# A change to a kernel

A Trainium2 kernel in raw Bass. Each change is traced through the code before it is run; then its result is given, and at the end why.

## The inputs

From the reference program:

~~~python
kernel_name = 'mk_prb_d2_jaxref_r4_9a1ab1'
~~~

The reference program's inputs, by name, type and shape:

~~~text
L0_attn_x: float32 [4, 1024, 256]
L0_attn_Wq: float32 [256, 256]
L0_attn_Wk: float32 [256, 256]
L0_attn_Wv: float32 [256, 256]
L0_ffn_Wr: float32 [256, 8]
L0_ffn_br: float32 [8]
L0_ffn_W1: float32 [8, 256, 1024]
L0_ffn_b1: float32 [8, 1024]
L0_ffn_W2: float32 [8, 1024, 256]
L0_ffn_b2: float32 [8, 256]
L1_attn_W_qkv: float32 [256, 768]
L1_attn_W_out: float32 [256, 256]
L1_ffn_W_r: float32 [256, 256]
L1_ffn_W_k: float32 [256, 256]
L1_ffn_W_v: float32 [256, 256]
L1_ffn_mu_r: float32 [256]
L1_ffn_mu_k: float32 [256]
~~~

## The kernel

This version passes the check below. Parts that the changes do not touch are left out, as marked.

~~~python
from contextlib import ExitStack
import concourse.bass as bass
from concourse import mybir
F32 = mybir.dt.float32
F32R = mybir.dt.float32r
BF16 = mybir.dt.bfloat16
I32 = mybir.dt.int32
U32 = mybir.dt.uint32
ALU = mybir.AluOpType
ACT = mybir.ActivationFunctionType
X = mybir.AxisListType.X
ds = bass.ds
P = 128
EPS = 1e-5
MASKED = -1e30
def hold(eng, semaphore, value, passed):
    eng.wait_ge(semaphore, value)
    eng.sem_inc(passed, 1)
class Shapes:
    def __init__(self, x, W1):
        self.B, self.T, self.D = x.shape
        self.E, _, self.H = W1.shape
# ... lines 23 to 26 left out
        self.NT = self.N // P
        self.K = 2
        self.SIZES = (4 * P, 2 * P, P)
        self.TURN = (0, 2, 1)
        blocks = (self.K * self.N + self.E * (P - 1)) // P
        fours = (blocks - 3 * self.E) // 4
        twos = self.E + 1
        self.COUNTS = (fours, twos, blocks - 4 * fours - 2 * twos)
# ... lines 35 to 40 stand in the diff
def constants(nc, s):
    ctx = s.ctx
    def sb(name, shape, dt=F32):
        return ctx.enter_context(nc.sbuf_tensor(name, shape, dt))
    s.x_acc = sb("x_acc", [P, s.NT * s.D])
    s.ident = sb("ident", [P, P])
    s.ident_b, s.above = sb("ident_b", [P, P], BF16), sb("above", [P, P], BF16)
# ... lines 48 to 53 stand in the diff
    s.eps = sb("eps", [P, 1])
    s.raw = sb("raw", [P, (s.DC * s.H + s.HC * s.D)])
    s.rows = sb("rows", [P, 2, 2, s.D])
    s.shared = sb("shared", [P, 2, 8 * s.D])
    s.wqkv = s.shared[:, 0, 0:s.DC * 3 * s.D].rearrange("p (c e) -> p c e", c=s.DC)
    s.wraw = s.shared[:, 1, 0:3 * s.DC * s.D].rearrange("p (n c e) -> p n c e", n=3, c=s.DC)
# ... lines 60 to 66 stand in the diff
    s.projecting = [ctx.enter_context(nc.semaphore(n)) for n in (
        "xh_ready", "xl_ready", "proj_mm", "proj_hi", "proj_lo")]
    s.attending = [ctx.enter_context(nc.semaphore(n)) for n in (
        "score_mm", "max_done", "prob_ready", "prob_turned", "pT_hi", "pT_lo", "pv_mm", "inv_done", "attended")]
    s.ps = ctx.enter_context(nc.psum_tensor("ps", [P, 8, 512], F32))
STEPS = ((7,), (6,), (5,), (4,), (3, 0), (2, 1))
def blocks_of(a):
    return sum(i + 1 for i in STEPS[a])
def rows_of(a):
    first = 0
# ... lines 77 to 89 stand in the diff
        slot = s.slots[:, s.K * t + k:s.K * t + k + 1]
        pool.indirect_dma_start(out=s.picked_rows[:, i, k, :], out_offset=None, in_=expert_out,
                                in_offset=bass.IndirectOffsetOnAxis(ap=slot, axis=0)).then_inc(s.gathered[i], 16)
def load_weights(sp, s, W1, W2, e, raw, loaded):
    n = s.DC * s.H
    sp.dma_start(raw[:, 0:n].rearrange("p (c h) -> p c h", c=s.DC),
# ... lines 96 to 102 stand in the diff
        def sb(name, shape, dt=F32):
            return ctx.enter_context(nc.sbuf_tensor(name, shape, dt))
        def sem(name):
            return ctx.enter_context(nc.semaphore(name))
        xnT_early = sb("xnT_early", [P, DC, (B - 1) * T])
# ... lines 108 to 122 left out
        lgT = sb("lgT", [P, 2, TQ])
        stats, mv = sb("stats", [P, NT, 6]), sb("mv", [P, NT, 2])
        std, rstd = sb("std", [P, NT]), sb("rstd", [P, NT])
# ... lines 126 to 132 stand in the diff
            "blocks", "rest_of_blocks", "ones_row", "running"))
        size_ends = sb("size_ends", [P, 3, E + 1])
        size_tiles = sb("size_tiles", [P, 3, E])
        start1, end1, end2, start2, step2, start3, step3 = (sb(n, [P, E]) for n in (
            "start1", "end1", "end2", "start2", "step2", "start3", "step3"))
        blocks_int = sb("blocks_int", [P, E], I32)
# ... lines 139 to 150 stand in the diff
            "w_turned", "wqkT_ready", "folded", "ah_ready", "al_ready"))
        b1_turned, b1_ready = sem("b1_turned"), sem("b1_ready")
        stats_done, mv_done, std_done, rstd_done, xn_ready = (sem(n) for n in (
            "stats_done", "mv_done", "std_done", "rstd_done", "xn_ready"))
        xn_stored = [sem(f"xn_stored{u}") for u in range(2)]
        turned, xnT_ready, lgT_mm, lgT_ready, lg_turned, lg_ready = (sem(n) for n in (
            "turned", "xnT_ready", "lgT_mm", "lgT_ready", "lg_turned", "lg_ready"))
# ... lines 158 to 165 stand in the diff
            return s.x_acc[:, ds(t * D, D)]
        def xnT(b, c, at):
            return s.xnT_last[:, c, at] if b == B - 1 else xnT_early[:, c, b * T + at.start:b * T + at.stop]
        def sequences(eng, body):
            for b in range(B - 1):
                body(b, b == 0, b == B - 2)
        NS = len(STEPS)
        NZ = DC * (T // 512)
        NPROJ = NZ + BT // 2
        def bank_of(n):
# ... lines 176 to 181 stand in the diff
            xv = x.rearrange("b (i p) d -> b p i d", p=P)
            for n, (b, tiles) in enumerate(UNITS):
                sp.dma_start(s.x_acc[:, tiles[0] * D:(tiles[-1] + 1) * D].rearrange("p (i d) -> p i d", d=D),
                             xv[b][:, tiles[0] - b * BT:tiles[-1] + 1 - b * BT]).then_inc(x_loaded[n], 16)
                if n == 1:
                    sp.wait_ge(padded, 2)
                    sp.dma_start(wr[:, :, 0:E], Wr.rearrange("(c p) e -> p c e", p=P)).then_inc(small_loaded, 16)
                    for q in range(P // Q):
                        sp.dma_start(brc[q * Q:q * Q + E, :], br.rearrange("(e a) -> e a", a=1)
                                     ).then_inc(small_loaded, 16)
                    sp.dma_start(b1r[:, :], b1.rearrange("e (c p) -> (e c) p", p=P)).then_inc(small_loaded, 16)
                if n == 2:
                    for m, w in enumerate((Wq, Wk, Wv)):
                        sp.dma_start(w3[:, m], w.rearrange("(c p) e -> p c e", p=P)).then_inc(w_loaded, 16)
            for b in range(B):
# ... lines 197 to 225 stand in the diff
            pool.memset(earlier[:, :], 1.0).then_inc(const_ready, 1)
            pool.memset(ones[:, :], 1.0).then_inc(const_ready, 1)
            pool.memset(s.eps[:, :], EPS).then_inc(const_ready, 1)
            pool.iota(tile_no[:, :], [[1, max(s.COUNTS)]], base=0, channel_multiplier=0,
                      allow_small_or_imprecise_dtypes=True).then_inc(const_ready, 1)
            pool.iota(rank8[:, :], [[-1, E]], base=E, channel_multiplier=0,
                      allow_small_or_imprecise_dtypes=True).then_inc(const_ready, 1)
            pool.wait_ge(const_ready, 8)
            for m in (s.ident, ident_b):
                pool.affine_select(out=m[:, :], in_=m[:, :], compare_op=ALU.not_equal, fill=1.0, base=0,
                                   pattern=[[-1, P]], channel_multiplier=1).then_inc(const_ready, 1)
            pool.affine_select(out=above[:, :], in_=above[:, :], compare_op=ALU.is_ge, fill=MASKED, base=0,
                               pattern=[[-1, P]], channel_multiplier=1).then_inc(const_ready, 1)
            pool.affine_select(out=earlier[:, :], in_=earlier[:, :], compare_op=ALU.is_gt, fill=0.0, base=0,
                               pattern=[[1, P]], channel_multiplier=-1).then_inc(const_ready, 1)
# ... lines 241 to 256 stand in the diff
            pe.wait_ge(small_loaded, 16 * (2 + P // Q))
            pe.transpose(ps[:, 7, 0:E * s.HC], b1r[:, :], s.ident[0:E * s.HC, 0:E * s.HC]).then_inc(b1_turned, 1)
# ... lines 259 to 316 left out
            def project(b, results):
                for n in results:
                    if n >= 4:
                        pe.wait_ge(proj_lo, NPROJ * b + n - 3)
                    bank = ps[:, bank_of(n), :]
# ... lines 322 to 341 left out
            pe.matmul(ps[:, 6, 0:NT * E], ones[:, :], R[6], start=True, stop=True).then_inc(counted, 1)
            def attend(b, first, last):
                def scores(a):
                    if a < 2:
                        pe.wait_ge(proj_lo, NPROJ * b + NZ + 1 + 2 * a)
                    for q, i, _ in rows_of(a):
                        L = (i + 1) * P
                        for h in range((L + 511) // 512):
                            w = min(512, L - 512 * h)
                            bank = ps[:, 2 * (a % 2) + q + h, 0:w]
# ... lines 352 to 355 left out
                        mm = pe.matmul(bank[:, w - P:w], ident_b[:, :], above[:, :], start=False, stop=True,
                                       skip_group_check=True)
                    mm.then_inc(score_mm, 1)
                def turn(a):
# ... lines 360 to 362 left out
                    for q, i, first_block in rows_of(a):
                        for j in range(i + 1):
                            n = first_block + j
# ... lines 366 to 376 stand in the diff
                            mm = three(ps[:, 6 + a % 2, q * D:(q + 1) * D], pTh[:, a % 2, n], pTl[:, a % 2, n],
                                       vh[:, j, :], vl[:, j, :], j == 0, j == i)
# ... lines 379 to 402 left out
        def _(act):
            act.wait_ge(const_ready, 12)
# ... lines 405 to 409 left out
            def turned_out(b):
                for q in range(4):
                    act.wait_ge(turned, 4 * b + q + 1)
                    at = slice(q // 2 * 512, (q // 2 + 1) * 512)
                    act.activation(xnT(b, q % 2, at), ps[:, q, :], ACT.Copy).then_inc(xnT_ready, 1)
# ... lines 415 to 428 left out
            act.activation(s.b1T[:, :], ps[:, 7, 0:E * s.HC], ACT.Copy).then_inc(b1_ready, 1)
# ... lines 430 to 434 left out
            act.activation(wh[:, :, :], w3[:, 2], ACT.Copy).then_inc(wh_ready, 1)
# ... lines 436 to 441 left out
            act.activation(xh[:, 0], xnT_early[:, :, 0:T], ACT.Copy).then_inc(xh_ready, 1)
# ... lines 443 to 466 left out
            def attend(b, first, last):
# ... lines 468 to 474 left out
                def turned_hi(a):
                    act.wait_ge(prob_turned, NS * b + a + 1)
                    act.wait_ge(attended, NS * b + a + 1)
# ... lines 478 to 488 stand in the diff
                        act.activation(xh[:, (b + 1) % 2], xnT_early[:, :, (b + 1) * T:(b + 2) * T], ACT.Copy
                                       ).then_inc(xh_ready, 1)
                if not last:
                    project_hi(b + 1, range(NPROJ - 1))
            sequences(act, attend)
        @block.vector
        def _(dve):
            V = nc.vector
            dve.sem_inc(attended, 2)
            dve.wait_ge(const_ready, 12)
# ... lines 499 to 507 left out
            def normalize(n):
# ... lines 509 to 513 left out
                if b >= 2:
                    dve.wait_ge(turned, 4 * (b - 1))
                    dve.wait_ge(xn_stored[b % 2], 16)
# ... lines 517 to 525 left out
            for n in range(2, len(UNITS)):
                if n + 1 < len(UNITS):
                    statistics(n + 1)
                if n == len(UNITS) - 1:
# ... lines 530 to 533 left out
                    V.scalar_tensor_tensor(al[:, :, :], ps[:, 7, :].rearrange("p (c d) -> p c d", c=DC), D ** -0.5,
                                           ah[:, :, :].bitcast(F32), ALU.mult, ALU.subtract).then_inc(al_ready, 1)
                normalize(n)
            steps = [0]
            def then(op):
                steps[0] += 1
                op.then_inc(step, 1)
                dve.wait_ge(step, steps[0])
# ... lines 542 to 557 left out
            dve.wait_ge(lg_ready, B)
            dve.wait_ge(turned, 4 * B)
            for u in range(2):
                dve.wait_ge(xn_stored[u], 16 * (B // 2))
# ... lines 562 to 578 left out
            V.tensor_tensor(R[6], R[3], R[4], ALU.add).then_inc(picked, 1)
# ... lines 580 to 623 left out
            def place_experts():
                sizes, firsts = s.SIZES, s.FIRST_ROW
# ... lines 626 to 636 left out
            def compare_ranks():
# ... lines 638 to 641 left out
                then(V.tensor_tensor(R[11], R[11], per_expert(step3[:, :]), ALU.mult))
            def rows_of_tokens():
                then(V.tensor_tensor(R[7], R[7], per_expert(start1[:, :]), ALU.add))
                then(V.tensor_tensor(R[7], R[7], R[10], ALU.add))
                then(V.tensor_tensor(R[7], R[7], R[11], ALU.add))
            def place_tokens(k):
                sv = s.slots[:, :].rearrange("p (t k) -> p t k", k=K)
# ... lines 649 to 654 stand in the diff
                    op = V.tensor_tensor(cmp[:, at:at + count, :],
                                         tile_no[:, 0:count].unsqueeze(2).to_broadcast([P, count, E - 1]),
                                         size_ends[:, n, 1:E].unsqueeze(1).to_broadcast([P, count, E - 1]), ALU.is_ge)
                then(op)
                then(V.tensor_reduce(cnt[:, :], cmp[:, :, :], X, ALU.add))
                V.tensor_copy(s.tile_expert[:, 0:MT], cnt[:, :]).then_inc(routed, 1)
            def attend(b, first, last):
# ... lines 662 to 673 left out
                def add_attention(a):
                    for q, i, _ in rows_of(a):
                        op = V.reciprocal(row_inv[:, i:i + 1], row_sum[:, i:i + 1])
# ... lines 677 to 682 stand in the diff
                    op.then_inc(attended, 1)
                def next_keys_lo(c):
                    dve.wait_ge(xh_ready, b + 2)
# ... lines 686 to 690 left out
                for a in range(NS):
# ... lines 692 to 695 left out
                    if first and a == 1:
                        count_twos_and_ones()
                    if first and a == 2:
                        compare_ranks()
                    if first and a == 3:
                        place_tokens(0)
# ... lines 702 to 707 stand in the diff
                    if 0 < a < NS - 1:
                        add_attention(a - 1)
                    if first and a == 0:
                        count_fours()
                    if first and a == 1:
# ... lines 713 to 718 stand in the diff
                    project_lo(b + 1, range(NZ))
                add_attention(NS - 2)
                add_attention(NS - 1)
                if not last:
                    project_lo(b + 1, range(NZ, NPROJ - 1))
            sequences(dve, attend)
class ExpertTile:
    LEAD = 2
    def __init__(self, s, place, lead=None):
        self.s, self.place, self.lead = s, place, lead
        units = [max(4, s.HC * z // 512) for z in s.SIZES]
        if lead is not None:
            self.kind, self.j, self.of_kind = 0, lead, lead
            self.unit, self.parity = lead * units[0], lead % 2
            self.pairs_before, self.big_before = lead // 2, lead // 2
        else:
            pair, n = place
            turn, self.kind = n // 3, s.TURN[n % 3]
            turns = 2 * pair + turn
            self.j = self.LEAD + 6 * pair + n
            self.of_kind = turns + (self.LEAD if self.kind == 0 else 0)
            before = turn * sum(units) + sum(units[k] for k in s.TURN[:n % 3])
            self.unit = self.LEAD * units[0] + 2 * sum(units) * pair + before
            self.parity = n % 2
            self.pairs_before = 1 + 3 * pair + n // 2
            self.big_before = 1 + pair
        assert all(u % 4 == 0 for u in units)
        self.size, self.units = s.SIZES[self.kind], units[self.kind]
        self.parts, self.chunks = self.size // P, s.HC // self.units
# ... lines 748 to 753 stand in the diff
        return isinstance(self.j, int) and self.j == self.s.MT - 1
    def following(self):
        if self.lead == 0:
            return ExpertTile(self.s, None, 1)
        if self.lead == 1:
# ... lines 759 to 764 stand in the diff
    for lead in range(ExpertTile.LEAD):
        body(ExpertTile(s, None, lead))
    rounds = s.COUNTS[2]
    with eng.Fori(0, rounds // 2) as pair:
        for n in range(6):
# ... lines 770 to 776 stand in the diff
    with ExitStack() as ctx:
        def sb(name, shape, dt=F32):
            return ctx.enter_context(nc.sbuf_tensor(name, shape, dt))
        def sem(name):
            return ctx.enter_context(nc.semaphore(name))
# ... lines 782 to 791 left out
        passed = sem("passed")
        b2_loaded = [sem(f"b2_loaded{u}") for u in range(2)]
        w1_loaded = [s.raw_loaded[0], sem("w1_loaded_odd")]
        w2_loaded = [s.raw_loaded[1], sem("w2_loaded_odd")]
        y_stored = [sem(f"y_stored{u}") for u in range(2)]
        last_stored = sem("last_stored")
        w1_hi, w1_lo, w2_hi, w2_lo = sem("w1_hi"), sem("w1_lo"), sem("w2_hi"), sem("w2_lo")
# ... lines 799 to 806 stand in the diff
        def y_part(part):
            return ps[:, 4 + part % 2, part // 2 * D:(part // 2 + 1) * D]
        block = ctx.enter_context(nc.Block())
        @block.sync
        def _(sp):
# ... lines 812 to 820 stand in the diff
                    load_weights(sp, s, W1, W2, e, raw[tile.parity],
                                 (w1_loaded[tile.parity], w2_loaded[tile.parity]))
                if tile.lead is None:
                    sp.wait_ge(y_done, tile.j - 1)
                sp.dma_start(b2row[:, tile.parity, :], b2[ds(e, 1), :].rearrange("e d -> (e d)").partition_broadcast(P)
                             ).then_inc(b2_loaded[tile.parity], 16)
                if tile.lead == 1:
                    sp.dma_start(s.wqkv, W_qkv.rearrange("(c p) e -> p c e", p=P)).then_inc(s.later_loaded, 16)
# ... lines 829 to 831 left out
                if tile.is_last():
                    sp.wait_ge(y_done, MT)
                    sp.dma_start(expert_out[ds(tile.row, tile.size), :].rearrange("(s p) d -> p s d", p=P),
                                 y[:, tile.parity, 0:tile.parts]).then_inc(last_stored, 16)
                    sp.wait_ge(last_stored, 16)
# ... lines 837 to 848 stand in the diff
        def _(pe):
            def three(out, ah, al, bh, bl, start, stop):
                pe.matmul(out, ah, bh, start=start, stop=False, skip_group_check=True)
# ... lines 852 to 864 stand in the diff
                for n in range(tile.chunks):
                    k = w * tile.chunks + n
                    if k % 2 == 0:
                        pe.wait_ge(w1_lo, NQ * tile.j + k // 2 + 1)
                    ws = slice(k * P, (k + 1) * P)
                    for c in range(DC):
                        mm = three(ps[:, w % 4, n * tile.size:(n + 1) * tile.size],
# ... lines 872 to 874 left out
            def down(tile, w):
                if w == 0 and not tile.is_first():
                    pe.wait_ge(y_done, tile.j)
                u, slot = tile.parity, w % 4
# ... lines 879 to 904 left out
        def _(act):
            def split(tile, q):
                cols = slice(q * H // NQ, (q + 1) * H // NQ)
                u = tile.parity
                if q == 0:
                    act.wait_ge(w1_loaded[u], 16 * tile.pairs_before + 16)
                act.activation(w1h[:, u, :, cols], w1raw[u][:, :, cols], ACT.Copy).then_inc(w1_hi, 1)
            def turned_hi(tile):
                act.wait_ge(rows_turned, tile.j + 1)
                act.activation(xTh[:, :, 0:tile.size], turned_rows(tile), ACT.Copy).then_inc(xT_hi, 1)
            first = ExpertTile(s, None, 0)
# ... lines 916 to 919 left out
            def body(tile):
                e = tile.expert(act)
                for w in range(tile.units):
                    at, slot = w % 2, w % 4
# ... lines 924 to 932 left out
                    act.activation(hh[:, slot, 0:tile.width], h32[:, at, 0:tile.width], ACT.Copy).then_inc(h_hi, 1)
                    if tile.is_last():
                        continue
                    later = tile.following()
# ... lines 937 to 947 left out
        def _(dve):
# ... lines 949 to 955 left out
            def split2(tile, q):
                ks = slice(2 * q, 2 * q + 2)
                u = tile.parity
                if q == 0:
                    dve.wait_ge(w2_loaded[u], 16 * tile.pairs_before + 16)
# ... lines 961 to 968 left out
            first = ExpertTile(s, None, 0)
# ... lines 970 to 973 left out
            def add_bias(tile):
                dve.wait_ge(down_mm, tile.j + 1)
                dve.wait_ge(b2_loaded[tile.parity], 16 * tile.pairs_before + 16)
                if tile.lead is None:
                    dve.wait_ge(y_stored[tile.parity], 16 * tile.pairs_before)
# ... lines 979 to 984 left out
            def body(tile):
                big = tile.units == 8
                later = None if tile.is_last() else tile.following()
                for w in range(tile.units):
                    slot = w % 4
# ... lines 990 to 1015 left out
def combine_and_layer1(nc, s, expert_out, W_out, mu_r, mu_k, rope_cos, rope_sin, out):
    B, BT, D, DC, T, K = s.B, s.BT, s.D, s.DC, s.T, s.K
# ... lines 1018 to 1022 left out
    ps = s.ps
    with ExitStack() as ctx:
        def sb(name, shape, dt=F32):
            return ctx.enter_context(nc.sbuf_tensor(name, shape, dt))
        def sem(name):
            return ctx.enter_context(nc.semaphore(name))
# ... lines 1029 to 1034 left out
        with ExitStack() as attention_only:
            def parts(name, shape):
                return [attention_only.enter_context(nc.sbuf_tensor(name + half, shape, F32R)) for half in "hl"]
# ... lines 1038 to 1061 left out
        loaded, const_ready, weights_turned, weights_ready, passed = (sem(n) for n in (
            "loaded", "const_ready1", "weights_turned", "weights_ready", "passed1"))
        first_added, combined = sem("first_added"), sem("combined")
        stats_done, mv_done, std_done, rstd_done, shift_done, xn_ready = (sem(n) for n in (
            "stats_done1", "mv_done1", "std_done1", "rstd_done1", "shift_done1", "xn_ready1"))
        turned, xnT_ready, mu_ready = sem("turned1"), sem("xnT_ready1"), sem("mu_ready")
        k_scaled, r_scaled, k_mixed, r_mixed = sem("k_scaled"), sem("r_scaled"), sem("k_mixed"), sem("r_mixed")
        qkv_mm, qkv_out, rotated, straight_done, summed, clipped, exp_done, feat_done = (sem(n) for n in (
            "qkv_mm", "qkv_out", "rotated", "straight_done", "summed", "clipped", "exp_done1", "feat_done"))
        k_mm, k_out, squared, r_mm, gate_ready = (sem(n) for n in ("k_mm", "k_out", "squared", "r_mm", "gate_ready"))
        qT_mm, qT_ready, kv_mm, kv_ready, v_mm, gated = (sem(n) for n in (
            "qT_mm", "qT_ready", "kv_mm", "kv_ready", "v_mm", "gated"))
        nd_mm, den_clipped, den_inv, att_ready, att_turned, oT_ready = (sem(n) for n in (
            "nd_mm", "den_clipped", "den_inv", "att_ready", "att_turned", "oT_ready"))
        wh_ready, wl_ready, xh_ready, xl_ready = (sem(n) for n in ("wh_ready1", "wl_ready1", "xh_ready1", "xl_ready1"))
        out_mm, out_added, final, stored = (sem(n) for n in ("out_mm", "out_added", "final", "stored"))
        gate_added, last_final = sem("gate_added"), sem("last_final")
# ... lines 1079 to 1091 left out
        def turns(b, u):
            i, size, count = units(b)[u]
# ... lines 1094 to 1098 left out
        NS = len(STEPS)
# ... lines 1100 to 1112 left out
        block = ctx.enter_context(nc.Block())
        @block.sync
        def _(sp):
# ... lines 1116 to 1131 left out
            sp.wait_ge(stored, 16 * (B - 1 + NG))
        @block.gpsimd
        def _(pool):
# ... lines 1135 to 1144 left out
            pool.memset(same_head[:, :], 1.0).then_inc(const_ready, 1)
            pool.memset(xnT[:, :, 0:1], 0.0).then_inc(const_ready, 1)
            pool.memset(v1[:, :, :, P:P + 1], 1.0).then_inc(const_ready, 1)
# ... lines 1148 to 1176 left out
        def _(pe):
# ... lines 1178 to 1184 left out
            def turn(b, u):
                i, size, count = units(b)[u]
# ... lines 1187 to 1209 left out
            def project(results):
                for n in results:
                    if n >= 4:
                        pe.wait_ge(proj_lo, PROJECTED + n - 3)
                    bank = ps[:, bank_of(n), :]
# ... lines 1215 to 1228 left out
            def scores(a):
                if a < 2:
                    pe.wait_ge(proj_lo, PROJECTED + NZ + 1 + 2 * a)
                for q, i, _ in rows_of(a):
                    L = (i + 1) * P
                    for h in range((L + 511) // 512):
                        w = min(512, L - 512 * h)
                        bank, ks = ps[:, 2 * (a % 2) + q + h, 0:w], slice(512 * h, 512 * h + w)
# ... lines 1237 to 1239 left out
                    mm = pe.matmul(bank[:, w - P:w], s.ident_b[:, :], s.above[:, :], start=False, stop=True,
                                   skip_group_check=True)
# ... lines 1242 to 1382 left out
        def _(act):
            def deviation(b, u):
                i, size, count = units(b)[u]
# ... lines 1386 to 1388 left out
            def normalized(b, u):
                i, size, count = units(b)[u]
                act.wait_ge(shift_done, count)
                for k in range(i, i + size):
                    op = act.activation(xn[:, k, :], x_tile(b * BT + k), ACT.Identity, bias=shift[:, k:k + 1],
                                        scale=rstd[:, k:k + 1])
# ... lines 1395 to 1435 left out
            act.activation(wqkvh[:, :, :], s.wqkv, ACT.Copy).then_inc(wh_ready, 1)
# ... lines 1437 to 1450 left out
            act.wait_ge(const_ready, 3)
# ... lines 1452 to 1454 left out
            def body(b, first, last):
                def features(n):
                    two = feat[:, 2 * n:2 * n + 2, :]
                    act.wait_ge(summed, NG * b + n + 1 + 2)
                    act.activation(two, straight[:, n % 2], ACT.Relu, scale=-1.0).then_inc(clipped, 1)
                    act.wait_ge(clipped, NG * b + n + 1)
                    act.activation(two, two, ACT.Exp, scale=-1.0).then_inc(exp_done, 1)
# ... lines 1462 to 1464 left out
                for n in range(NG):
                    act.wait_ge(qkv_mm, NG * b + n + 1)
                    act.wait_ge(summed, NG * b + n + 1)
                    for j in range(2):
                        bank = ps[:, (4 + 3 * n + j) % 8, :]
# ... lines 1470 to 1498 left out
                for n in range(4):
                    act.wait_ge(qT_mm, 4 * b + n + 1)
                    h, c = n // 2, n % 2
                    act.activation(qT[:, c, h * HB:(h + 1) * HB], ps[:, n, :], ACT.Copy).then_inc(qT_ready, 1)
# ... lines 1503 to 1506 left out
                for m in range(4):
                    h, c = m // 2, m % 2
                    act.wait_ge(att_turned, 4 * b + m + 1)
                    act.activation(oT[:, c, h * HB:(h + 1) * HB], ps[:, 2 + c, :], ACT.Copy).then_inc(oT_ready, 1)
# ... lines 1511 to 1516 left out
        def _(dve):
# ... lines 1518 to 1525 left out
            def add_rows(b, u, k):
                start, size, count = units(b)[u]
                for i in range(start, start + size):
                    t = b * BT + i
                    if k == 0:
                        dve.wait_ge(s.gathered[i], 16 * K * (b + 1))
# ... lines 1532 to 1538 left out
            def measure(b, u):
                start, size, count = units(b)[u]
# ... lines 1541 to 1552 left out
            def scales(b, u):
                i, size, count = units(b)[u]
# ... lines 1555 to 1625 left out
            def body(b, first, last):
# ... lines 1627 to 1632 left out
                def turn_by_position(n):
# ... lines 1634 to 1637 left out
                    V.tensor_tensor(a.rearrange("p j (h f) -> p j h f", f=HD),
                                    qk[:, n % 2].rearrange("p j (h f) -> p j h f", f=HD),
                                    cos[:, 2 * n:2 * n + 2, :].unsqueeze(2).to_broadcast([P, 2, 2 * D // HD, HD]),
                                    ALU.mult).then_inc(straight_done, 1)
# ... lines 1642 to 1651 left out
                    V.tensor_tensor(a, a, rot[:, n % 2], ALU.add).then_inc(summed, 1)
                def feature(n):
                    dve.wait_ge(exp_done, NG * b + n + 1)
                    two = feat[:, 2 * n:2 * n + 2, :]
                    V.scalar_tensor_tensor(two, straight[:, n % 2], 0.0, two, ALU.max, ALU.add).then_inc(feat_done, 1)
# ... lines 1657 to 1663 left out
                def apply_gate(n):
                    dve.wait_ge(v_mm, NG * b + n + 1)
                    at = gate[:, 2 * n:2 * n + 2, :]
                    V.tensor_tensor(at, pair_of_tiles(ps[:, (6 + n) % 8, :]), at, ALU.mult).then_inc(gated, 1)
# ... lines 1668 to 1702 left out
                for n in range(NG):
# ... lines 1704 to 1708 left out
                    V.tensor_tensor(x_tile(b * BT + 2 * n, 2), x_tile(b * BT + 2 * n, 2), ps[:, 4 + n, :], ALU.add
                                    ).then_inc(last_final if last else out_added, 1)
# ... lines 1711 to 1713 left out
            V.tensor_scalar(rest_of_mu[:, :, :], mu[:, :, :], -1.0, 1.0, ALU.mult, ALU.add).then_inc(mu_ready, 1)
            dve.wait_ge(mu_ready, 1)
            dve.wait_ge(const_ready, 6)
            sequences(dve, body)
# ... lines 1718 to 1733 stand in the diff
        "L0_ffn_W2", "L0_ffn_b2", "L1_attn_W_qkv", "L1_attn_W_out", "L1_ffn_W_r", "L1_ffn_W_k", "L1_ffn_W_v",
        "L1_ffn_mu_r", "L1_ffn_mu_k"]
_HEADS, _ROPE_BASE = 16, 500000.0
# ... lines 1737 to 1744 left out
def kernel(**inputs):
# ... lines 1746 to 1749 left out
    _, T, D = inputs["L0_attn_x"].shape
# ... lines 1751 to 1760 left out
~~~

## The check

Each version is built for the chip and then run in the instruction-level simulator with its race detector on. The run must end, and the outputs must be finite and agree with the reference within bounds. A version can fail by a data race, a semaphore race, a deadlock, NaN or inf, wrong values, a read of memory that it has not written, or a refusal by the build. The simulator fills memory that was never written with NaN and refuses most reads of bytes that still belong to an earlier tile.

## Change 1, to the kernel above

~~~diff
--- before.py
+++ after.py
@@ -35,6 +35,7 @@
         self.FIRST_ROW = (0, fours * 4 * P, (fours * 4 + twos * 2) * P)
         self.FIRST_TILE = (0, fours, fours + twos)
         self.MT = sum(self.COUNTS)
+        self.NB = blocks
         self.ROWS = blocks * P
         assert self.DC == 2 and self.B == 4 and self.HC == 8
         assert self.COUNTS[0] == self.COUNTS[1] + 2 and self.COUNTS[1] == self.COUNTS[2] == 9
@@ -48,6 +49,7 @@
     s.xnT_last = sb("xnT_last", [P, s.DC, s.T])
     s.folded = sb("folded", [P, 4, s.DC, s.D], F32R)
     s.slots = sb("slots", [P, s.NT * s.K], U32)
+    s.row_tokens = sb("row_tokens", [P, s.NB], U32)
     s.gates = sb("gates", [P, s.NT * s.K])
     s.tile_expert = sb("tile_expert", [P, s.MT + 1], I32)
     s.b1T = sb("b1T", [P, s.E * s.HC])
@@ -60,7 +62,6 @@
     s.rows_beyond = s.shared[:, :, 6 * s.D:].rearrange("p u (s d) -> p u s d", d=s.D)
     s.picked_rows = s.raw[:, 0:s.BT * s.K * s.D].rearrange("p (i k d) -> p i k d", i=s.BT, k=s.K)
     s.rows_loaded = [ctx.enter_context(nc.semaphore(f"rows_loaded{u}")) for u in range(2)]
-    s.beyond_loaded = [ctx.enter_context(nc.semaphore(f"beyond_loaded{u}")) for u in range(2)]
     s.later_loaded = ctx.enter_context(nc.semaphore("later_loaded"))
     s.gathered = [ctx.enter_context(nc.semaphore(f"gathered{u}")) for u in range(s.BT)]
     s.raw_loaded = [ctx.enter_context(nc.semaphore(f"raw_loaded{n}")) for n in range(2)]
@@ -77,13 +78,14 @@
     for q, i in enumerate(STEPS[a]):
         yield q, i, first
         first += i + 1
-def load_rows_of_tile(sp, s, dispatched, row, size, u):
-    near = min(size, 2 * P)
-    sp.dma_start(s.rows[:, u, 0:near // P], dispatched[ds(row, near), :].rearrange("(s p) d -> p s d", p=P)
-                 ).then_inc(s.rows_loaded[u], 16)
-    if size > near:
-        sp.dma_start(s.rows_beyond[:, u], dispatched[ds(row + near, near), :].rearrange("(s p) d -> p s d", p=P)
-                     ).then_inc(s.beyond_loaded[u], 16)
+def rows_part(s, tile, part):
+    return s.rows[:, tile.parity, part] if part < 2 else s.rows_beyond[:, tile.parity, part - 2]
+def fetch_rows(pool, s, xn_rows, tile):
+    for part in range(tile.parts):
+        token = s.row_tokens[:, ds(tile.block + part, 1)]
+        pool.indirect_dma_start(out=rows_part(s, tile, part), out_offset=None, in_=xn_rows,
+                                in_offset=bass.IndirectOffsetOnAxis(ap=token, axis=0)
+                                ).then_inc(s.rows_loaded[tile.parity], 16)
 def gather(pool, s, expert_out, b, i):
     t = b * s.BT + i
     for k in range(s.K):
@@ -96,7 +98,7 @@
                  W1.rearrange("e (c p) h -> e p c h", p=P)[e]).then_inc(loaded[0], 16)
     sp.dma_start(raw[:, n:].rearrange("p (k d) -> p k d", k=s.HC),
                  W2.rearrange("e (k p) d -> e p k d", p=P)[e]).then_inc(loaded[1], 16)
-def norm_route_attend(nc, s, x, Wq, Wk, Wv, Wr, br, b1, W1, W2, xn_rows, dispatched):
+def norm_route_attend(nc, s, x, Wq, Wk, Wv, Wr, br, b1, W1, W2, xn_rows):
     B, BT, NT, D, DC, E, K, T, MT = s.B, s.BT, s.NT, s.D, s.DC, s.E, s.K, s.T, s.MT
     ps = s.ps
     with ExitStack() as ctx:
@@ -126,7 +128,7 @@
         unused = sb("unused_root", [P, 1])
         b1r = sb("b1r", [E * s.HC, P])
         rest = s.shared[:, 0, 3 * DC * D:]
-        logits, zero = rest[:, 0:NT * E], rest[:, NT * E:NT * E + D]
+        logits = rest[:, 0:NT * E]
         R = [s.raw[:, n * NT * E:(n + 1) * NT * E].rearrange("p (t e) -> p t e", e=E) for n in range(12)]
         col = sb("col", [P, 8, NT])
         blocks, rest_of_blocks, ones_row, running = (sb(n, [P, E]) for n in (
@@ -139,12 +141,22 @@
         rank8, tile_no = sb("rank8", [P, E]), sb("tile_no", [P, max(s.COUNTS)])
         cmp = s.raw[:, 12 * NT * E:12 * NT * E + MT * (E - 1)].rearrange("p (j e) -> p j e", e=E - 1)
         cnt = sb("cnt", [P, MT])
-        xrow = s.rows[:, :, :, :].rearrange("p u s d -> p (u s) d")
+        NB, GROUP = s.NB, 8
+        number_b, token_in_tile = sb("number_b", [P, P], BF16), sb("token_in_tile", [P, 1])
+        tile_of_slot, block_of_slot, row_in_block = (sb(n, [P, NT * K], BF16) for n in (
+            "tile_of_slot", "block_of_slot", "row_in_block"))
+        part_of_slot = sb("part_of_slot", [P, NT * K], I32)
+        is_row, is_block = sb("is_row", [P, GROUP, P], BF16), sb("is_block", [P, GROUP, NB], BF16)
+        token_parts = sb("token_parts", [P, GROUP, 2, NB], BF16)
+        token_sums, token_no = rest[:, NT * E:NT * E + 2 * NB], rest[:, NT * E + 2 * NB:NT * E + 3 * NB]
+        number, tile_of_slot_f = token_sums[:, 0:P], token_no[:, 0:NT * K]
         UNITS = [(0, range(0, BT // 2)), (0, range(BT // 2, BT))] + [
             (b, range(b * BT, (b + 1) * BT)) for b in range(1, B)]
         x_loaded = [sem(f"x_loaded{n}") for n in range(len(UNITS))]
         w_loaded, small_loaded = sem("w_loaded"), sem("small_loaded")
-        const_ready, zero_ready, zero_filled = sem("const_ready"), sem("zero_ready"), sem("zero_filled")
+        const_ready, numbers_ready = sem("const_ready"), sem("numbers_ready")
+        block_found, tiles_scaled, tokens_scaled, table_mm, table_added, tabled = (sem(n) for n in (
+            "block_found", "tiles_scaled", "tokens_scaled", "table_mm", "table_added", "tabled"))
         padded = sem("padded")
         wh_ready, wl_ready = sem("wh_ready"), sem("wl_ready")
         w_turned, wqkT_ready, folded, ah_ready, al_ready = (sem(n) for n in (
@@ -158,8 +170,6 @@
         step = sem("step")
         centered, exp_done, picked, counted, routed = (sem(n) for n in (
             "centered", "exp_done", "picked", "counted", "routed"))
-        row_loaded = [sem(f"row_loaded{u}") for u in range(4)]
-        scattered = [sem(f"scattered{u}") for u in range(4)]
         xh_ready, xl_ready, proj_mm, proj_hi, proj_lo = s.projecting
         score_mm, max_done, prob_ready, prob_turned, pT_hi, pT_lo, pv_mm, inv_done, attended = s.attending
         def x_tile(t):
@@ -176,6 +186,8 @@
             return 7 if n == NPROJ - 1 else (1, 3, 2, 0)[n % 4]
         def score_columns(a, q, i):
             return ps[:, 2 * (a % 2):2 * (a % 2) + 2, :].rearrange("p h k -> p (h k)")[:, 512 * q:512 * q + (i + 1) * P]
+        def found_in(bank):
+            return ps[:, bank, D:D + 2 * NB]
         block = ctx.enter_context(nc.Block())
         @block.sync
         def _(sp):
@@ -197,29 +209,15 @@
                 sp.wait_ge(xn_ready, b + 2)
                 sp.dma_start(xn_rows.rearrange("(b i p) d -> b p i d", b=B, p=P)[b], xn[:, b % 2]
                              ).then_inc(xn_stored[b % 2], 16)
-            sp.wait_ge(zero_ready, 1)
-            nz = s.ROWS // P
-            sp.dma_start(dispatched.rearrange("(p n) d -> p n d", p=P),
-                         zero[:, :].unsqueeze(1).to_broadcast([P, nz, D])).then_inc(zero_filled, 16)
             for u in range(2):
                 sp.wait_ge(xn_stored[u], 16 * (B // 2))
-            def load_rows(t, u):
-                sp.dma_start(xrow[:, u], xn_rows[t * P:(t + 1) * P, :]).then_inc(row_loaded[u], 16)
-            for t in range(NT):
-                if t >= 4:
-                    sp.wait_ge(scattered[t % 4], 16 * K * (t // 4))
-                load_rows(t, t % 4)
             sp.wait_ge(routed, 1)
             e = sp.value_load(s.tile_expert[0:1, 0:1], min_val=0, max_val=E - 1)
             load_weights(sp, s, W1, W2, e, s.raw, s.raw_loaded)
-            for u in range(4):
-                sp.wait_ge(scattered[u], 16 * K * (NT // 4))
-            load_rows_of_tile(sp, s, dispatched, 0, s.SIZES[0], 0)
         @block.gpsimd
         def _(pool):
             pool.memset(wr[:, :, :], 0.0).then_inc(padded, 1)
             pool.memset(brc[:, :], 0.0).then_inc(padded, 1)
-            pool.memset(zero[:, :], 0.0).then_inc(zero_ready, 1)
             pool.memset(s.ident[:, :], 0.0).then_inc(const_ready, 1)
             pool.memset(ident_b[:, :], 0.0).then_inc(const_ready, 1)
             pool.memset(above[:, :], 0.0).then_inc(const_ready, 1)
@@ -241,16 +239,19 @@
             pool.wait_ge(wh_ready, 1)
             pool.tensor_tensor(wl[:, :, :], w3[:, 2], wh[:, :, :].bitcast(F32), ALU.subtract
                                ).then_inc(wl_ready, 1)
-            pool.wait_ge(routed, 1)
-            pool.wait_ge(zero_filled, 16)
-            for t in range(NT):
-                pool.wait_ge(row_loaded[t % 4], 16 * (t // 4) + 16)
-                for k in range(K):
-                    slot = s.slots[:, K * t + k:K * t + k + 1]
-                    pool.indirect_dma_start(out=dispatched, out_offset=bass.IndirectOffsetOnAxis(ap=slot, axis=0),
-                                            in_=xrow[:, t % 4], in_offset=None).then_inc(scattered[t % 4], 16)
-            for u in range(4):
-                pool.wait_ge(scattered[u], 16 * K * (NT // 4))
+            pool.iota(number[:, :], [[1, P]], base=0, channel_multiplier=0, allow_small_or_imprecise_dtypes=True
+                      ).then_inc(numbers_ready, 1)
+            pool.iota(tile_of_slot_f[:, :], [[1, NT], [0, K]], base=0, channel_multiplier=0,
+                      allow_small_or_imprecise_dtypes=True).then_inc(numbers_ready, 1)
+            pool.iota(token_in_tile[:, :], [[0, 1]], base=0, channel_multiplier=1, allow_small_or_imprecise_dtypes=True
+                      ).then_inc(numbers_ready, 1)
+            pool.wait_ge(numbers_ready, 3)
+            pool.tensor_copy(number_b[:, :], number[:, :]).then_inc(numbers_ready, 1)
+            pool.tensor_copy(tile_of_slot[:, :], tile_of_slot_f[:, :]).then_inc(numbers_ready, 1)
+            pool.wait_ge(tabled, 1)
+            for u in range(2):
+                pool.wait_ge(xn_stored[u], 16 * (B // 2))
+            fetch_rows(pool, s, xn_rows, ExpertTile(s, None, 0))
         @block.tensor
         def _(pe):
             pe.wait_ge(const_ready, 12)
@@ -366,11 +367,20 @@
                             mm = pe.transpose(ps[:, 4 + n // 4, (n % 4) * P:(n % 4 + 1) * P],
                                               prob[:, a % 2, 512 * q + j * P:512 * q + (j + 1) * P], s.ident[:, :])
                     mm.then_inc(prob_turned, 1)
+                def add_to_table(group, bank):
+                    pe.wait_ge(tiles_scaled, group + 1)
+                    pe.wait_ge(tokens_scaled, group + 1)
+                    for m in range(GROUP):
+                        mm = pe.matmul(found_in(bank), is_row[:, m, :], token_parts[:, m].rearrange("p h n -> p (h n)"),
+                                       start=(m == 0), stop=(m == GROUP - 1), skip_group_check=True)
+                    mm.then_inc(table_mm, 1)
                 def values(a):
                     pe.wait_ge(pT_lo, NS * b + a + 1)
                     if a == 0:
                         pe.wait_ge(proj_lo, NPROJ * (b + 1))
                     pe.wait_ge(attended, NS * b + a + 1)
+                    if not first and a < 4:
+                        add_to_table(4 * (b - 1) + a, 6 + a % 2)
                     for q, i, first_block in rows_of(a):
                         for j in range(i + 1):
                             n = first_block + j
@@ -478,11 +488,17 @@
                     n = blocks_of(a)
                     act.activation(pTh[:, a % 2, 0:n, :].rearrange("p j q -> p (j q)"),
                                    ps[:, 4:6, :].rearrange("p h k -> p (h k)")[:, 0:n * P], ACT.Copy).then_inc(pT_hi, 1)
+                def scale_tokens(group):
+                    act.wait_ge(block_found, group + 1)
+                    act.activation(token_parts[:, :, 1, :], is_block[:, :, :], ACT.Copy, scale=token_in_tile[:, 0:1]
+                                   ).then_inc(tokens_scaled, 1)
                 softmax(0)
                 for a in range(NS):
                     if a + 1 < NS:
                         softmax(a + 1)
                     turned_hi(a)
+                    if not first and a < 4:
+                        scale_tokens(4 * (b - 1) + a)
                     if a == 0:
                         project_hi(b, [NPROJ - 1])
                     if a == 1 and not last:
@@ -649,6 +665,37 @@
                 then(V.tensor_tensor(R[0], R[7], R[3 + k], ALU.mult))
                 then(V.tensor_reduce(col[:, 1, :], R[0], X, ALU.add))
                 then(V.tensor_copy(sv[:, :, k], col[:, 1, :]))
+            def parts_of_slots():
+                whole = s.slots[:, :].bitcast(I32)
+                then(V.tensor_scalar(part_of_slot[:, :], whole, 7, None, ALU.arith_shift_right))
+                then(V.tensor_copy(block_of_slot[:, :], part_of_slot[:, :]))
+                then(V.tensor_scalar(part_of_slot[:, :], whole, P - 1, None, ALU.bitwise_and))
+                then(V.tensor_copy(row_in_block[:, :], part_of_slot[:, :]))
+                dve.wait_ge(numbers_ready, 5)
+            def find_rows(group):
+                at = slice(group * GROUP, (group + 1) * GROUP)
+                def spread(a, n):
+                    return a.unsqueeze(2).to_broadcast([P, GROUP, n])
+                V.tensor_tensor(is_block[:, :, :], number_b[:, 0:NB].unsqueeze(1).to_broadcast([P, GROUP, NB]),
+                                spread(block_of_slot[:, at], NB), ALU.is_equal).then_inc(block_found, 1)
+                V.tensor_tensor(is_row[:, :, :], number_b[:, :].unsqueeze(1).to_broadcast([P, GROUP, P]),
+                                spread(row_in_block[:, at], P), ALU.is_equal)
+                dve.wait_ge(block_found, group + 1)
+                V.tensor_tensor(token_parts[:, :, 0, :], is_block[:, :, :], spread(tile_of_slot[:, at], NB), ALU.mult
+                                ).then_inc(tiles_scaled, 1)
+            def sum_tokens(group, bank):
+                dve.wait_ge(table_mm, group + 1)
+                if group == 0:
+                    V.tensor_copy(token_sums[:, :], found_in(bank)).then_inc(table_added, 1)
+                else:
+                    dve.wait_ge(table_added, group)
+                    V.tensor_tensor(token_sums[:, :], token_sums[:, :], found_in(bank), ALU.add
+                                    ).then_inc(table_added, 1)
+            def tokens_of_rows():
+                dve.wait_ge(table_added, NT * K // GROUP)
+                then(V.scalar_tensor_tensor(token_no[:, :], token_sums[:, 0:NB], float(P), token_sums[:, NB:2 * NB],
+                                            ALU.mult, ALU.add))
+                V.tensor_copy(s.row_tokens[:, :], token_no[:, :]).then_inc(tabled, 1)
             def tiles_of_experts():
                 for n in range(3):
                     count, at = s.COUNTS[n], s.FIRST_TILE[n]
@@ -677,6 +724,8 @@
                     op.then_inc(inv_done, 1)
                     dve.wait_ge(inv_done, NS * b + a + 1)
                     dve.wait_ge(pv_mm, NS * b + a + 1)
+                    if not first and a < 4:
+                        sum_tokens(4 * (b - 1) + a, 6 + a % 2)
                     for q, i, _ in rows_of(a):
                         op = V.scalar_tensor_tensor(x_tile(b * BT + i), ps[:, 6 + a % 2, q * D:(q + 1) * D],
                                                     row_inv[:, i:i + 1], x_tile(b * BT + i), ALU.mult, ALU.add)
@@ -702,6 +751,7 @@
                         place_tokens(1)
                     if first and a == 4:
                         tiles_of_experts()
+                        parts_of_slots()
                     turned_lo(a)
                     if a == 0:
                         project_lo(b, [NPROJ - 1])
@@ -713,6 +763,10 @@
                         place_experts()
                     if first and a == 2:
                         rows_of_tokens()
+                    if not first and a < 4:
+                        find_rows(4 * (b - 1) + a)
+                    if last and a == NS - 2:
+                        tokens_of_rows()
                     if a in (2, 3) and not last:
                         next_keys_lo(a - 2)
                 if not last:
@@ -748,6 +802,10 @@
         self.width = self.chunks * self.size
         self.row = s.FIRST_ROW[self.kind] + self.size * self.of_kind
         self.table = s.FIRST_TILE[self.kind] + self.of_kind
+        self.block = s.FIRST_ROW[self.kind] // P + self.size // P * self.of_kind
+        sizes = [s.SIZES[k] // P for k in s.TURN + s.TURN]
+        self.parts_loaded = self.parts if lead is not None else (
+            4 + sum(sizes) // 2 * pair + sum(sizes[n % 2:n + 1:2]))
     def is_first(self):
         return self.lead == 0
     def is_last(self):
@@ -759,6 +817,13 @@
             return ExpertTile(self.s, (0, 0))
         pair, n = self.place
         return ExpertTile(self.s, (pair, n + 1) if n < 5 else (pair + 1, 0))
+    def after_next(self):
+        if self.lead is not None:
+            return ExpertTile(self.s, (0, self.lead))
+        pair, n = self.place
+        if isinstance(self.j, int) and self.j + 2 >= self.s.MT:
+            return None
+        return ExpertTile(self.s, (pair, n + 2) if n < 4 else (pair + 1, n - 4))
     def expert(self, eng):
         return eng.value_load(self.s.tile_expert[0:1, ds(self.table, 1)], min_val=0, max_val=self.s.E - 1)
 def expert_tiles(eng, s, body):
@@ -770,7 +835,7 @@
             body(ExpertTile(s, (pair, n)))
     for n in range(3):
         body(ExpertTile(s, (rounds // 2, n)))
-def experts(nc, s, W1, W2, b2, W_qkv, W_r, W_k, W_v, dispatched, expert_out):
+def experts(nc, s, W1, W2, b2, W_qkv, W_r, W_k, W_v, xn_rows, expert_out):
     D, DC, E, H, HC, MT = s.D, s.DC, s.E, s.H, s.HC, s.MT
     NQ = HC // 2
     ps = s.ps
@@ -799,8 +864,6 @@
         rows_turned, xT_hi, xT_lo = sem("rows_turned"), sem("xT_hi"), sem("xT_lo")
         up_mm, relu_done, h_hi, h_lo, down_mm, y_done = (sem(n) for n in (
             "up_mm", "relu_done", "h_hi", "h_lo", "down_mm", "y_done"))
-        def rows_part(tile, part):
-            return (s.rows[:, tile.parity, part] if part < 2 else s.rows_beyond[:, tile.parity, part - 2])
         def turned_rows(tile):
             return ps[:, 6:8, :].rearrange("p b m -> p (b m)")[:, 0:DC * tile.size].rearrange(
                 "p (c m) -> p c m", c=DC)
@@ -812,9 +875,6 @@
             def load(tile):
                 e = tile.expert(sp)
                 if not tile.is_first():
-                    if tile.lead is None:
-                        sp.wait_ge(rows_turned, tile.j - 1)
-                    load_rows_of_tile(sp, s, dispatched, tile.row, tile.size, tile.parity)
                     if tile.lead is None:
                         sp.wait_ge(w1_lo, NQ * (tile.j - 1))
                         sp.wait_ge(w2_lo, NQ * (tile.j - 1))
@@ -837,12 +897,20 @@
             expert_tiles(sp, s, load)
         @block.gpsimd
         def _(pool):
-            def store(tile):
+            def fetch_and_store(tile):
+                later = tile.after_next()
+                if later is not None:
+                    hold(pool, rows_turned, tile.j + 1, passed)
+                    fetch_rows(pool, s, xn_rows, later)
                 if not tile.is_last():
                     hold(pool, y_done, tile.j + 1, passed)
                     pool.dma_start(expert_out[ds(tile.row, tile.size), :].rearrange("(s p) d -> p s d", p=P),
                                    y[:, tile.parity, 0:tile.parts]).then_inc(y_stored[tile.parity], 16)
-            expert_tiles(pool, s, store)
+            fetch_rows(pool, s, xn_rows, ExpertTile(s, None, 1))
+            for lead in range(ExpertTile.LEAD):
+                fetch_and_store(ExpertTile(s, None, lead))
+            for n in range(3 * s.COUNTS[2]):
+                fetch_and_store(ExpertTile(s, (n // 6, n % 6)))
             for u in range(2):
                 pool.wait_ge(y_stored[u], 16 * (MT // 2))
         @block.tensor
@@ -852,13 +920,11 @@
                 pe.matmul(out, ah, bl, start=False, stop=False, skip_group_check=True)
                 return pe.matmul(out, al, bh, start=False, stop=stop, skip_group_check=True)
             def turn_rows(tile):
-                pe.wait_ge(s.rows_loaded[tile.parity], 16 * tile.pairs_before + 16)
-                if tile.parts > 2:
-                    pe.wait_ge(s.beyond_loaded[tile.parity], 16 * tile.big_before + 16)
+                pe.wait_ge(s.rows_loaded[tile.parity], 16 * tile.parts_loaded)
                 for c in range(DC):
                     for part in range(tile.parts):
                         mm = pe.transpose(turned_rows(tile)[:, c, part * P:(part + 1) * P],
-                                          rows_part(tile, part)[:, c * P:(c + 1) * P], s.ident[:, :])
+                                          rows_part(s, tile, part)[:, c * P:(c + 1) * P], s.ident[:, :])
                 mm.then_inc(rows_turned, 1)
             def up(tile, w):
                 u = tile.parity
@@ -1718,16 +1784,15 @@
 def build(nc, t, out):
     s = Shapes(t["L0_attn_x"], t["L0_ffn_W1"])
     xn_rows = nc.dram_tensor("xn_rows", [s.N, s.D], F32, kind="Internal").ap()
-    dispatched = nc.dram_tensor("dispatched", [s.ROWS, s.D], F32, kind="Internal").ap()
     expert_out = nc.dram_tensor("expert_out", [s.ROWS, s.D], F32, kind="Internal").ap()
     with ExitStack() as ctx:
         s.ctx = ctx
         constants(nc, s)
         norm_route_attend(nc, s, t["L0_attn_x"], t["L0_attn_Wq"], t["L0_attn_Wk"], t["L0_attn_Wv"],
                           t["L0_ffn_Wr"], t["L0_ffn_br"], t["L0_ffn_b1"], t["L0_ffn_W1"], t["L0_ffn_W2"],
-                          xn_rows, dispatched)
+                          xn_rows)
         experts(nc, s, t["L0_ffn_W1"], t["L0_ffn_W2"], t["L0_ffn_b2"], t["L1_attn_W_qkv"], t["L1_ffn_W_r"],
-                t["L1_ffn_W_k"], t["L1_ffn_W_v"], dispatched, expert_out)
+                t["L1_ffn_W_k"], t["L1_ffn_W_v"], xn_rows, expert_out)
         combine_and_layer1(nc, s, expert_out, t["L1_attn_W_out"], t["L1_ffn_mu_r"], t["L1_ffn_mu_k"],
                            t["rope_cos"], t["rope_sin"], out)
 _INS = ["L0_attn_x", "L0_attn_Wq", "L0_attn_Wk", "L0_attn_Wv", "L0_ffn_Wr", "L0_ffn_br", "L0_ffn_W1", "L0_ffn_b1",
~~~

### Trace

1. The hunks in order.
   - `Shapes`: adds `NB = blocks`.
   - `constants`: adds `row_tokens` [P, NB] U32 and drops `beyond_loaded`.
   - `load_rows_of_tile` becomes `rows_part` and `fetch_rows` (indirect gathers counted on `rows_loaded`).
   - Routing allocations: `zero` and `xrow` go. `number_b`, `token_in_tile`, `is_row`, `is_block`, `token_parts`, `part_of_slot` and others come. `token_sums` and `token_no` alias `rest`.
   - Semaphores: `zero_ready`, `zero_filled`, `row_loaded`, `scattered` go. `numbers_ready`, `block_found`, `tiles_scaled`, `tokens_scaled`, `table_mm`, `table_added`, `tabled` come.
   - SP loses the zero fill and row loads. Pool loses the scatter and gains iotas, copies and the first fetch.
   - PE: `add_to_table` on banks 6 and 7, columns D to D+2·NB.
   - ACT: `scale_tokens` after `turned_hi(a)`.
   - DVE: `parts_of_slots`, `find_rows`, `sum_tokens`, `tokens_of_rows`.
   - `ExpertTile`: `block`, `parts_loaded`, `after_next`.
   - `experts`: SP no longer loads rows; Pool fetches and stores, unrolled; PE waits once on `rows_loaded`.
   - `build`: `dispatched` removed.

2. Numbers. `COUNTS[0] == COUNTS[1] + 2` with 9 and 9 gives (11, 9, 9), so MT = 29 and blocks = 44 + 18 + 9 = 71 = NB. `STEPS` names eight tiles, so BT = 8, NT = 32 and NT·K = 64 slots, which is 8 groups of 8. `sequences` runs b = 0, 1, 2. With `not first and a < 4`, b = 1 gives groups 0..3 and b = 2 gives 4..7. Every group is visited once.

3. Do the aliases in `rest` fit? `shared` is 8·D = 2048 wide with D = 256, so `rest` holds 512 columns from 1536. Logits take 32·8 = 256, `token_sums` 142 and `token_no` 71, in all 469. The region also equals `rows_beyond` for u = 0, which the four-part fetch of lead 0 writes. That fetch follows `pool.wait_ge(tabled, 1)`, and `tabled` comes from the copy that reads `token_no` last. `number` and `tile_of_slot_f` are consumed by Pool copies behind `numbers_ready`, and DVE waits for 5 in `parts_of_slots` before `token_sums` is written.

4. PSUM. `found_in(bank)` is columns 256 to 397 of bank 6 or 7. For a < 4 each step has one tile, so attention uses columns 0 to 255. The table's `start` clears bits in the whole bank, as the Trainium skill's PSUM page states, but `values` begins its own group after the table group has closed, and data remain. PE enters after `pe.wait_ge(attended, NS * b + a + 1)`; with the initial increment of 2 this covers step a−2, whose `sum_tokens` precedes its `attended` increment on DVE. DVE reads after `pv_mm` and `table_mm`. No two engines hold the bank together.

5. Reuse of `is_row`, `is_block`, `token_parts`. `find_rows` at step a = 1 follows `add_attention(0)`, which waits for `pv_mm` and `table_mm` of step 0. From group 3 to group 4 the tail `add_attention` calls intervene. Reuse is ordered.

6. Now the waits between engines, at b = 1, a = 0, group 0. The ACT order is:
   `turned_hi(a)`
   `scale_tokens(4 * (b - 1) + a)`
   `project_hi(b, [NPROJ - 1])`.
   Inside the middle call stands `act.wait_ge(block_found, group + 1)`, here `block_found >= 1`.

7. Who raises `block_found`? Only the first instruction of `find_rows`, on DVE. The DVE order in the same step is `turned_lo(a)`, then `if a == 0: project_lo(b, [NPROJ - 1])`, then `add_attention` (skipped at a = 0), the `first` branches (skipped), then `find_rows(0)`. So `block_found` reaches 1 only after DVE has passed `project_lo(1, [NPROJ - 1])`.

8. What does `project_lo` need? Its body is among the omitted lines, so its wait cannot be quoted. The names and counts show the pairing: `projecting` holds "proj_mm", "proj_hi", "proj_lo"; ACT runs `project_hi` and DVE runs `project_lo` over the same result lists, just as ACT makes `pT_hi` and DVE `pT_lo`. A low half is the value less its high half, as in `V.scalar_tensor_tensor(al..., ah..., ALU.subtract)`, so the low half of the last projection consumes the high half that ACT writes. Without that dependence the passing version would race on it.

9. The cycle: ACT stands at `block_found >= 1` and has not run `project_hi(1, [NPROJ - 1])`. DVE stands in `project_lo(1, [NPROJ - 1])` for that high half and has not run `find_rows(0)`. Each instruction stream is in order, so neither can skip. Can an earlier event satisfy either? `block_found` has no other increment, and b = 0 calls no `find_rows`. The high half for n = NPROJ−1 is left out of the earlier call, `project_hi(b + 1, range(NPROJ - 1))`, so it is not made during b = 0.

10. Could PE or Pool break it? PE in `values(0)` waits `proj_lo >= NPROJ * (b + 1)`, which is the same missing low half. Pool waits for `tabled`. SP depends on `routed`, raised in b = 0, but its load touches neither semaphore. For a = 1, 2, 3 the order would be harmless, since no projection stands between the two in that way; a = 0 alone closes the loop.

11. Remaining places. `parts_loaded`: TURN (0, 2, 1) gives sizes 4, 1, 2, 4, 1, 2. Each parity totals 7 a pair, and the base is 4 from the lead. For n = 0 the count is 8, and for n = 1 it is 5. These match the DMAs issued per parity. `after_next` from lead 0 gives (0, 0), from n = 4 gives (pair + 1, 0), and ends at j + 2 >= 29. Each fetch waits on `rows_turned` for the buffer it refills.

12. Padding rows sum to zero and so fetch token 0, within bounds. Matmul operands `is_row` and `token_parts` are both BF16 holding integers up to 127, exact. `row_tokens` is written whole before any fetch.

13. Weighing: the table arithmetic, buffer reuse and gather counts hold. The order at a = 0 of the second sequence is met on every schedule, before any gathered row is read. The one unseen link is the wait in `project_lo` for ACT's high half, which the data flow requires. The forecast is that ACT, DVE and PE stop at b = 1, a = 0.

Verdict before the run: it deadlocks (chance of passing: 5 in 100).

### Result

The version deadlocked.

~~~text
DeadlockException: Deadlock detected!
simulate(): machine quiescent with 16 timeline(s) still parked — deadlock:
  Core 0: ACT waits for DVE, DVE waits for ACT.
  The program has branches, so an instruction said to be still to come may never run.
  Core 0: ACT is stuck at I-1514 (Activation, kernel.py:493): block_found (Sem136) is 0 and must be >= 1. DVE I-1987 (TensorTensor
~~~

## Trying a fix

Steps 6 to 9 found it. The message has ACT stuck with `block_found` (Sem136) at 0, needing 1, ahead of `project_hi(b, [NPROJ - 1])`; its DVE entry is cut at TensorTensor I-1987, likely in `project_lo`. ACT must make that high half before awaiting `find_rows(0)`.

~~~diff
--- before.py
+++ after.py
@@ -498,8 +498,8 @@
                         softmax(a + 1)
                     turned_hi(a)
+                    if a == 0:
+                        project_hi(b, [NPROJ - 1])
                     if not first and a < 4:
                         scale_tokens(4 * (b - 1) + a)
-                    if a == 0:
-                        project_hi(b, [NPROJ - 1])
                     if a == 1 and not last:
                         act.activation(xh[:, (b + 1) % 2], xnT_early[:, :, (b + 1) * T:(b + 2) * T], ACT.Copy
~~~

With the high half issued first, DVE can leave `project_lo`, reach `find_rows(0)` and raise `block_found`; ACT then scales the tokens and PE finds both counts for `add_to_table`. The waits and buffers keep their pairing, as the token scaling still precedes step 1. The risk is what the stop hid: the PE order in left-out lines, the table sums, and the gathers in `experts` have not run yet. Their counts agree on paper, so a pass is likely. Chance of passing: 80 in 100.

The patched version passed the check.

The run confirms that the order of the two ACT calls caused the stop, and no fault hid behind it in the simulator; the patched version was not run on a chip. The patch cures the cycle and gives up no part of the change. Placing I-1987 in `project_lo` was a guess: it may be `find_rows`'s first `tensor_tensor`. Calling `find_rows` ahead of `project_lo` at a = 0 is another candidate, untested.

## Why change 1 failed

The deciding rule comes from the code together with the Trainium skill's statements that each engine has its own instruction stream and that the ScalarE and VectorE queues are strict FIFO. Before the change no wait for DVE's row search stood ahead of `project_hi(b, [NPROJ - 1])`. A chip should hang too, since the skill's page on hangs lists unsatisfiable semaphore waits as a cause. That was not run.

The trace in hindsight. Steps 6 to 9 decided it: the order of calls on ACT set against the order on DVE.

Step 8 rested on left-out lines, since it inferred the wait in `project_lo` from paired names and the data flow. The runs bear out that DVE needed the ACT call that the patch moved; they do not show the semaphore's name.

The recounts hold: 44 + 18 + 9 = 71 blocks, 64 slots in 8 groups, 256 + 142 + 71 = 469 of 512 columns, and `parts_loaded` 8 and 5. The patched version passed with the table, the gathers and their counts as the change wrote them.

Step 13 forecast that PE stops as well. The message names only ACT and DVE in the cycle, but the printed `proj_lo` wait in `values(0)` agrees.

To carry over. When a change adds a wait between two engines that already hand results to each other, list the calls of both engines in that loop trip. Check that the new wait does not stand ahead of work that the other engine needs before it reaches the increment.
